# A change to a kernel

A Trainium2 kernel in raw Bass. Each change is traced through the code before it is run; then its result is given, and at the end why.

## The inputs

From the reference program:

~~~python
kernel_name = 'mk_metaformer_d1_conv_nchw128_r4_97de3a'
~~~

The reference program's inputs, by name, type and shape:

~~~text
x: float32 [8, 32, 16, 16]
L0_conv_freq_weights: float32 [32]
L0_conv_wq: float32 [32, 32]
L0_conv_bq: float32 [32]
L0_conv_wk: float32 [32, 32]
L0_conv_bk: float32 [32]
L0_conv_wv: float32 [32, 32]
L0_conv_bv: float32 [32]
L0_conv_wo: float32 [32, 32]
L0_conv_bo: float32 [32]
L0_ffn_gate_w: float32 [16, 32]
L0_ffn_gate_b: float32 [16]
L0_ffn_weight1: float32 [16, 33, 128]
L0_ffn_weight2: float32 [16, 129, 32]
~~~

## The kernel

This version passes the check below. Lines that stand in the diff are not repeated here, as marked.

~~~python
from contextlib import ExitStack
import numpy as np
import concourse.bass as bass
from concourse import mybir
B, C, H, W = 8, 32, 16, 16
N = H * W
GROUPS = 2
B4 = B // GROUPS
P = B4 * C
HALF = N // 2
# ... lines 11 to 27 stand in the diff
        out[name] = slice(at, at + width)
        at += width
# ... lines 30 to 37 stand in the diff
            where, width = columns(cols)
            tile = sb(name, [P, width])
            return tile, {k: tile[:, s] for k, s in where.items()}
        norm_tile, nw = unpack("norm_tile", NORM_COLS)
        proj_tile, pw = unpack("proj_tile", PROJ_COLS)
        gate_tile, gw = unpack("gate_tile", GATE_COLS)
        ffn_tile, fw = unpack("ffn_tile", FFN_COLS)
        ident = pw["ident"]
        x_sb = sb("x_sb", [P, GROUPS, N])
        eps = sb("eps", [P, 2])
        sq = sb("sq", [P, GROUPS, N])
        log_var = sb("log_var", [P, GROUPS, N])
        rstd = sb("rstd", [P, GROUPS, N])
        y = sb("y", [P, GROUPS, N])
# ... lines 52 to 65 stand in the diff
        ones_row = sb("ones_row", [1, N])
        top = sb("top", [P, K])
        neg_top = sb("neg_top", [P, 1])
        marked = sb("marked", [P, N])
        chosen = sb("chosen", [P, N])
        gexp = sb("gexp", [P, N])
        gsum = sb("gsum", [P, 1])
        grcp = sb("grcp", [P, 1])
        gprob = sb("gprob", [P, N])
        gprobT = sb("gprobT", [P, 2, P])
# ... lines 76 to 105 stand in the diff
        xc_done, sq_done, var_done = sem("xc_done"), sem("sq_done"), sem("var_done")
        log_done, rstd_done, y_done = sem("log_done"), sem("rstd_done"), sem("y_done")
        wvo_done, wvo_copied = sem("wvo_done"), sem("wvo_copied")
# ... lines 109 to 116 stand in the diff
        mark_done, chosen_done, gexp_done = sem("mark_done"), sem("chosen_done"), sem("gexp_done")
        grcp_done, gprob_done = sem("grcp_done"), sem("gprob_done")
        tok_done, tok_copied, gpT_done, gpT_copied = sem("tok_done"), sem("tok_copied"), sem("gpT_done"), sem("gpT_copied")
        pool_done, pool_copied, stack_done, stack_copied = sem("pool_done"), sem("pool_copied"), sem("stack_done"), sem("stack_copied")
        hid_done, gelu_done, eo_done, eo_copied = sem("hid_done"), sem("gelu_done"), sem("eo_done"), sem("eo_copied")
        tiled_done, tiled_copied, scat_done = sem("tiled_done"), sem("tiled_copied"), sem("scat_done")
        result_done, stored = sem("result_done"), sem("stored")
        x_cm = x.rearrange("(g b) c h w -> g (b c) (h w)", g=GROUPS)
        out_cm = out.rearrange("(g b) c h w -> g (b c) (h w)", g=GROUPS)
        block = ctx.enter_context(nc.Block())
        @block.sync
# ... lines 128 to 146 stand in the diff
            for g in range(GROUPS):
                act.wait_ge(var_done, g + 1)
                nc.scalar.activation(log_var[:, g, :], var_ps[g], ACT.Ln, bias=eps[:, 0:1]).then_inc(log_done, 1)
                act.wait_ge(log_done, g + 1)
                nc.scalar.activation(rstd[:, g, :], log_var[:, g, :], ACT.Exp, scale=-0.5).then_inc(rstd_done, 1)
# ... lines 152 to 202 stand in the diff
                                               ALU.mult, ALU.mult).then_inc(y_done, 1)
            for g in range(GROUPS):
# ... lines 205 to 251 stand in the diff
                                           ALU.mult, ALU.mult).then_inc(gprob_done, 1)
            dve.wait_ge(gpT_done, 1)
            nc.vector.tensor_copy(gprobT[:, :, :], gpT_ps).then_inc(gpT_copied, 1)
            dve.wait_ge(pool_done, 1)
            nc.vector.tensor_tensor(pooled[:, :], pool_ps, gw["own_batch"], ALU.mult).then_inc(pool_copied, 1)
            dve.wait_ge(stack_done, 1)
            nc.vector.tensor_tensor(pooled_bd[:, :, :, :], stack_ps,
# ... lines 259 to 267 stand in the diff
                dve.wait_ge(scat_done, g + 1)
                nc.vector.tensor_tensor(result[:, g, :], scat_ps[g], t[:, g, :], ALU.add).then_inc(result_done, 1)
# ... lines 270 to 301 stand in the diff
                        if g and h == 0:
                            pe.wait_ge(exp_done, 2 * (b4 + 1))
                        rows = slice(C * b4, C * (b4 + 1))
                        s = mm(score_ps[b4][:, h, :], q[rows, g, h * HALF:(h + 1) * HALF], k[rows, g, :],
                               start=True, stop=True)
# ... lines 307 to 335 stand in the diff
                if b >= 1:
# ... lines 337 to 349 stand in the diff
                last = mm(logit_ps, gw["gate"][:, g * P:(g + 1) * P], tn[:, g, :],
                          start=False, stop=(g == GROUPS - 1))
            last.then_inc(logit_done, 1)
            for g in range(GROUPS):
                for h in range(2):
                    last = nc.tensor.transpose(tok_ps[:, g, h, :], tn[:, g, h * HALF:(h + 1) * HALF], ident)
            last.then_inc(tok_done, 1)
            pe.wait_ge(gprob_done, 1)
            for h in range(2):
                last = nc.tensor.transpose(gpT_ps[:, h, :], gprob[:, h * HALF:(h + 1) * HALF], ident)
            last.then_inc(gpT_done, 1)
            pe.wait_ge(gpT_copied, 1)
            pe.wait_ge(tok_copied, 1)
            for g in range(GROUPS):
                rows = slice(g * B4 * E, (g + 1) * B4 * E)
                for h in range(2):
                    last = mm(pool_ps[:, rows], tn_tok[:, g, h, :], gprobT[:, h, rows],
                              start=(h == 0), stop=(h == 1))
            last.then_inc(pool_done, 1)
            pe.wait_ge(pool_copied, 1)
# ... lines 370 to 375 stand in the diff
                          pooled_bd[:, j, :, :].rearrange("p b e -> p (b e)"),
# ... lines 377 to 389 stand in the diff
                   start=True, stop=True).then_inc(scat_done, 1)
def block_diagonal(w):
    r, c = w.shape
    d = np.zeros((B4, r, B4, c), w.dtype)
    for b4 in range(B4):
        d[b4, :, b4, :] = w
    return d.reshape(B4 * r, B4 * c)
def packed(cols, parts):
    where, width = columns(cols)
    a = np.zeros((P, width), np.float32)
    for name, part in parts.items():
        a[0:part.shape[0], where[name]] = part
    return a
def kernel(x, L0_conv_freq_weights, L0_conv_wq, L0_conv_bq, L0_conv_wk, L0_conv_bk, L0_conv_wv, L0_conv_bv,
           L0_conv_wo, L0_conv_bo, L0_ffn_gate_w, L0_ffn_gate_b, L0_ffn_weight1, L0_ffn_weight2):
    import concourse.bacc as bacc
    from concourse.bass_utils import run_bass_kernel_spmd
    f = lambda a: np.asarray(a)
    eye = np.eye(C, dtype=np.float32)
    average = block_diagonal(np.full((C, C), 1.0 / C, np.float32))
    per_channel = lambda a: np.tile(f(a), B4).reshape(P, 1)
    row = np.arange(P)
    gate = np.zeros((P, GROUPS, GROUPS, B4 * E), np.float32)
    for g in range(GROUPS):
        gate[:, g, g, :] = block_diagonal(f(L0_ffn_gate_w).T)
    slot = np.zeros((E4, C, J, B, E4), np.float32)
    for e4 in range(E4):
        slot[e4, :, :, :, e4] = 1.0
    expert = np.zeros((J, E4, J, B, E4), np.float32)
    for e in range(E):
        expert[e // E4, e % E4, e // E4, :, e % E4] = 1.0
    w1, w2 = f(L0_ffn_weight1), f(L0_ffn_weight2)
    arrays = {
        "x": np.ascontiguousarray(f(x)),
        "norm_pack": packed(NORM_COLS, {
            "center": np.eye(P, dtype=np.float32) - average, "average": average,
            "freq": per_channel(L0_conv_freq_weights), "bq": per_channel(L0_conv_bq),
            "bk": per_channel(L0_conv_bk), "bv": per_channel(L0_conv_bv), "bo": per_channel(L0_conv_bo)}),
        "proj_pack": packed(PROJ_COLS, {
            "wq": block_diagonal(f(L0_conv_wq).T), "wk": block_diagonal(f(L0_conv_wk).T),
            "wv": block_diagonal(f(L0_conv_wv)), "wo": block_diagonal(f(L0_conv_wo).T),
            "ident": np.eye(P, dtype=np.float32)}),
        "gate_pack": packed(GATE_COLS, {
            "gate": gate.reshape(P, GROUPS * P), "gate_b": np.tile(f(L0_ffn_gate_b), B).reshape(1, P),
            "own_batch": (row[:, None] // C == (row[None, :] // E) % B4).astype(np.float32),
            "stack": np.tile(eye, (B4, B4)),
            "own_slot": slot.reshape(P, P),
            "own_rows": (row[:, None] // E == np.arange(GROUPS * P)[None, :] // C).astype(np.float32)}),
        "ffn_pack": packed(FFN_COLS, {
# ... lines 439 to 445 stand in the diff
    out = nc.dram_tensor("out", (B, C, H, W), F32, kind="ExternalOutput").ap()
    build(nc, *args, out)
    r = run_bass_kernel_spmd(nc, [arrays], core_ids=[0])
    return r.results[0]["out"]
~~~

## The check

Each version is built for the chip and then run in the instruction-level simulator with its race detector on. The run must end, and the outputs must be finite and agree with the reference within bounds. A version can fail by a data race, a semaphore race, a deadlock, NaN or inf, wrong values, a read of memory that it has not written, or a refusal by the build. The simulator fills memory that was never written with NaN and refuses most reads of bytes that still belong to an earlier tile.

## Change 1, to the kernel above

~~~diff
--- before.py
+++ after.py
@@ -11,17 +11,22 @@
 E, K, HID = 16, 8, 128
 E4 = P // C
 J = E // E4
+START_WARM = 6
 LN_C_EPS, LN_T_EPS = 1e-6, 1e-5
 SCALE = float(C) ** -0.5
+P_SCALE = 4096.0
+PARTS = 3
 NOT_A_LOGIT = float(np.finfo(np.float32).min)
 F32 = mybir.dt.float32
+BF16 = mybir.dt.bfloat16
+F16 = mybir.dt.float16
 ALU = mybir.AluOpType
 ACT = mybir.ActivationFunctionType
 AX = mybir.AxisListType
 NORM_COLS = {"center": P, "average": P, "freq": 1, "bq": 1, "bk": 1, "bv": 1, "bo": 1}
 PROJ_COLS = {"wq": P, "wk": P, "wv": P, "wo": P, "ident": P}
 GATE_COLS = {"gate": GROUPS * P, "gate_b": P, "own_batch": P, "stack": P, "own_slot": P, "own_rows": GROUPS * P}
-FFN_COLS = {"w1": J * HID, "w2": E * C, "b1": HID, "expert_of": P, "b2": E, "tiled_ident": GROUPS * P}
+FFN_COLS = {"w1": J * HID, "w2": E * C, "b1": HID, "expert_of": P, "row_expert": P, "b2": C, "tiled_ident": GROUPS * P}
 def columns(cols):
     at, out = 0, {}
     for name, width in cols.items():
@@ -30,8 +35,8 @@
     return out, at
 def build(nc, x, norm_pack, proj_pack, gate_pack, ffn_pack, out):
     with ExitStack() as ctx:
-        def sb(name, shape):
-            return ctx.enter_context(nc.sbuf_tensor(name, shape, F32))
+        def sb(name, shape, dtype=F32):
+            return ctx.enter_context(nc.sbuf_tensor(name, shape, dtype))
         def sem(name):
             return ctx.enter_context(nc.semaphore(name))
         def unpack(name, cols):
@@ -52,14 +57,19 @@
         q = sb("q", [P, GROUPS, N])
         k = sb("k", [P, GROUPS, N])
         wvo = sb("wvo", [P, P])
-        bv_wide = sb("bv_wide", [P, HALF])
-        v = sb("v", [P, GROUPS, 2, P])
+        bias_out = sb("bias_out", [P, 1])
+        x_bias = sb("x_bias", [P, GROUPS, N])
+        v = sb("v", [P, GROUPS, 2, B4, C])
+        v_rest = sb("v_rest", [P, GROUPS, 2, B4, C])
+        v_parts = sb("v_parts", [P, GROUPS, 2, B4, PARTS, C], BF16)
         neg_max = sb("neg_max", [P, B, 2])
         row_sum = sb("row_sum", [P, B, 2])
         row_rcp = sb("row_rcp", [P, B, 2])
         expd = sb("expd", [P, 3, 2, N])
-        probs = sb("probs", [P, 3, 2, N])
-        probsT = sb("probsT", [P, 2, 2, N])
+        p_hi = sb("p_hi", [P, 2, 2, N], F16)
+        p_lo = sb("p_lo", [P, 2, 2, N], F16)
+        attn_sum = sb("attn_sum", [P, GROUPS, 2, B4, C])
+        attn = sb("attn", [P, GROUPS, 2, B4, C])
         t = sb("t", [P, GROUPS, N])
         tn = sb("tn", [P, GROUPS, N])
         tn_tok = sb("tn_tok", [P, GROUPS, 2, P])
@@ -76,30 +86,34 @@
         pooled = sb("pooled", [P, P])
         pooled_bd = sb("pooled_bd", [P, J, B, E4])
         hidden = sb("hidden", [P, J, B, E4])
-        ffn_out = sb("ffn_out", [C, B, E])
+        ffn_out = sb("ffn_out", [P, B, J, E4])
         ffn_bd = sb("ffn_bd", [P, GROUPS * P])
         result = sb("result", [P, GROUPS, N])
+        warm = sb("warm", [P, 1], BF16)
         bank = [ctx.enter_context(nc.psum_tensor(f"bank{i}", [P, 512], F32)) for i in range(8)]
         xc_ps = [bank[6][:, 0:N], bank[7][:, 0:N]]
         var_ps = [bank[4][:, 0:N], bank[5][:, 0:N]]
         q_ps = [bank[6][:, 0:N], bank[7][:, 0:N]]
         k_ps = [bank[4][:, 0:N], bank[5][:, 0:N]]
         wvo_ps = bank[3][:, 0:P]
-        v_ps = [bank[2][:, 0:2 * P], bank[3][:, 0:2 * P]]
+        bias_ps = bank[3][:, P:P + 1]
+        v_ps = [bank[2][:, 0:2 * P], bank[5][:, 0:2 * P]]
         score_ps = [bank[i][:, :].rearrange("p (h m) -> p h m", h=2) for i in range(B4)]
         turn_ps = [bank[4 + i][:, :].rearrange("p (h n) -> p h n", h=2) for i in range(2)]
-        attn_ps = [bank[6][:, 0:N], bank[7][:, 0:N]]
-        xc2_ps = [bank[0][:, 0:N], bank[1][:, 0:N]]
-        var2_ps = [bank[2][:, 0:N], bank[3][:, 0:N]]
+        attn_ps = [bank[6 + i][:, 0:4 * PARTS * C].rearrange("p (b h s) -> p b h s", b=2, h=2) for i in range(2)]
+        back_ps = [bank[0][:, 0:N], bank[2][:, 0:N]]
+        xc2_ps = [bank[1][:, 0:N], bank[3][:, 0:N]]
+        var2_ps = [bank[0][:, 0:N], bank[2][:, 0:N]]
         logit_ps = bank[4][:, 0:N]
         tok_ps = bank[0][:, :].rearrange("p (g h c) -> p g h c", g=GROUPS, h=2)
         gpT_ps = bank[5][:, 0:2 * P].rearrange("p (h r) -> p h r", h=2)
         pool_ps = bank[2][:, 0:P]
         stack_ps = bank[3][:, 0:P].rearrange("p (b j e) -> p j b e", b=B, j=J)
         hid_ps = bank[4][:, 0:P]
-        eo_ps = bank[5][0:C, 0:P]
+        eo_ps = bank[5][:, 0:P]
         tiled_ps = bank[6][:, 0:GROUPS * P]
         scat_ps = [bank[0][:, 0:N], bank[1][:, 0:N]]
+        warm_ps = bank[7]
         x_in = [sem(f"x_in{g}") for g in range(GROUPS)]
         norm_in, proj_in, gate_in, ffn_in = sem("norm_in"), sem("proj_in"), sem("gate_in"), sem("ffn_in")
         ready = sem("ready")
@@ -109,8 +123,10 @@
         qp_done, kp_done, vp_done = sem("qp_done"), sem("kp_done"), sem("vp_done")
         q_done, k_done, v_done = sem("q_done"), sem("k_done"), sem("v_done")
         score_done, max_done, exp_done = sem("score_done"), sem("max_done"), sem("exp_done")
-        rcp_done, probs_done = sem("rcp_done"), sem("probs_done")
-        turn_done, turned, attn_done = sem("turn_done"), sem("turned"), sem("attn_done")
+        rcp_done, bias_done = sem("rcp_done"), sem("bias_done")
+        turn_done, hi_done, lo_done, attn_done = sem("turn_done"), sem("hi_done"), sem("lo_done"), sem("attn_done")
+        split_step, split_done, x_bias_done = sem("split_step"), sem("split_done"), sem("x_bias_done")
+        summed, scaled, back_done = sem("summed"), sem("scaled"), sem("back_done")
         t_done, xc2_done, sq2_done, var2_done = sem("t_done"), sem("xc2_done"), sem("sq2_done"), sem("var2_done")
         log2_done, rstd2_done, tn_done = sem("log2_done"), sem("rstd2_done"), sem("tn_done")
         logit_done, top_done, neg_done = sem("logit_done"), sem("top_done"), sem("neg_done")
@@ -128,19 +144,34 @@
         def _(sp):
             sp.dma_start(x_sb[:, 0, :], x_cm[0]).then_inc(x_in[0], 16)
             sp.dma_start(x_sb[:, 1, :], x_cm[1]).then_inc(x_in[1], 16)
+            sp.dma_start(proj_tile[:, :], proj_pack).then_inc(proj_in, 16)
             sp.dma_start(gate_tile[:, :], gate_pack).then_inc(gate_in, 16)
+            sp.dma_start(ffn_tile[:, :], ffn_pack).then_inc(ffn_in, 16)
             sp.wait_ge(result_done, 1)
             sp.dma_start(out_cm[0], result[:, 0, :]).then_inc(stored, 16)
-            sp.wait_ge(result_done, 2)
-            sp.dma_start(out_cm[1], result[:, 1, :]).then_inc(stored, 16)
             sp.wait_ge(stored, 16 * GROUPS)
+        @block.gpsimd
+        def _(pool):
+            def step(ins, n):
+                ins.then_inc(split_step, 1)
+                pool.wait_ge(split_step, n)
+            pool.wait_ge(bias_done, 1)
+            pool.wait_ge(x_in[0], 16)
+            pool.wait_ge(x_in[1], 16)
+            for g in range(GROUPS):
+                pool.wait_ge(v_done, g + 1)
+                part = [v_parts[:, g, :, :, s, :] for s in range(PARTS)]
+                step(nc.gpsimd.tensor_copy(part[0], v[:, g]), 3 * g + 1)
+                step(nc.gpsimd.tensor_tensor(v_rest[:, g], v[:, g], part[0], ALU.subtract), 3 * g + 2)
+                step(nc.gpsimd.tensor_copy(part[1], v_rest[:, g]), 3 * g + 3)
+                nc.gpsimd.tensor_tensor(part[2], v_rest[:, g], part[1], ALU.subtract).then_inc(split_done, 1)
+            nc.gpsimd.tensor_scalar(x_bias[:, :, :], x_sb[:, :, :], bias_out[:, :], 1.0, ALU.add,
+                                    ALU.mult).then_inc(x_bias_done, 1)
         @block.scalar
         def _(act):
             act.dma_start(norm_tile[:, :], norm_pack).then_inc(norm_in, 16)
-            act.dma_start(proj_tile[:, :], proj_pack).then_inc(proj_in, 16)
-            act.dma_start(ffn_tile[:, :], ffn_pack).then_inc(ffn_in, 16)
             nc.scalar.preload_act_table_set("natural_log_exp_and_others")
-            act.wait_ge(ready, 1)
+            act.wait_ge(ready, 3)
             for g in range(GROUPS):
                 act.wait_ge(xc_done, g + 1)
                 nc.scalar.activation(sq[:, g, :], xc_ps[g], ACT.Square).then_inc(sq_done, 1)
@@ -152,51 +183,62 @@
             for g in range(GROUPS):
                 act.wait_ge(kp_done, g + 1)
                 nc.scalar.activation(k[:, g, :], k_ps[g], ACT.Identity, bias=nw["bk"]).then_inc(k_done, 1)
+            for g in range(GROUPS):
+                act.wait_ge(vp_done, g + 1)
+                nc.scalar.copy(v[:, g].rearrange("p h b c -> p (h b c)"), v_ps[g]).then_inc(v_done, 1)
             def exponentials(b):
                 act.wait_ge(max_done, b + 1)
                 if b >= 3:
-                    act.wait_ge(probs_done, b - 2)
+                    act.wait_ge(turn_done, b - 2)
                 for h in range(2):
                     nc.scalar.activation(expd[:, b % 3, h, :], score_ps[b % B4][:, h, :], ACT.Exp,
                                          bias=neg_max[:, b, h:h + 1],
                                          accum_out=row_sum[:, b, h:h + 1]).then_inc(exp_done, 1)
-            def evacuate_turned(b):
+            def high_part(b):
                 act.wait_ge(turn_done, b + 1)
                 if b >= 2:
                     act.wait_ge(attn_done, b - 1)
-                nc.scalar.copy(probsT[:, b % 2, :, :], turn_ps[b % 2]).then_inc(turned, 1)
+                nc.scalar.activation(p_hi[:, b % 2], turn_ps[b % 2], ACT.Identity,
+                                     scale=P_SCALE).then_inc(hi_done, 1)
+            def square(g):
+                act.wait_ge(xc2_done, g + 1)
+                nc.scalar.activation(sq[:, g, :], xc2_ps[g], ACT.Square).then_inc(sq2_done, 1)
+            def inverse_deviation(g):
+                act.wait_ge(var2_done, g + 1)
+                nc.scalar.activation(log_var[:, g, :], var2_ps[g], ACT.Ln, bias=eps[:, 1:2]).then_inc(log2_done, 1)
+                act.wait_ge(log2_done, g + 1)
+                nc.scalar.activation(rstd[:, g, :], log_var[:, g, :], ACT.Exp, scale=-0.5).then_inc(rstd2_done, 1)
             for b in range(B + 1):
                 if b < B:
                     exponentials(b)
                 if b >= 1:
-                    evacuate_turned(b - 1)
-            for g in range(GROUPS):
-                act.wait_ge(xc2_done, g + 1)
-                nc.scalar.activation(sq[:, g, :], xc2_ps[g], ACT.Square).then_inc(sq2_done, 1)
-                act.wait_ge(var2_done, g + 1)
-                nc.scalar.activation(log_var[:, g, :], var2_ps[g], ACT.Ln, bias=eps[:, 1:2]).then_inc(log2_done, 1)
-                act.wait_ge(log2_done, g + 1)
-                nc.scalar.activation(rstd[:, g, :], log_var[:, g, :], ACT.Exp, scale=-0.5).then_inc(rstd2_done, 1)
+                    high_part(b - 1)
+            square(0)
+            inverse_deviation(0)
+            square(1)
+            inverse_deviation(1)
             act.wait_ge(neg_done, 1)
+            act.wait_ge(mark_done, 1)
             nc.scalar.activation(gexp[:, :], logit_ps, ACT.Exp, bias=neg_top[:, :],
                                  accum_out=gsum[:, :]).then_inc(gexp_done, 1)
-            nc.scalar.preload_act_table(ACT.Gelu)
             act.wait_ge(tok_done, 1)
             nc.scalar.copy(tn_tok[:, :, :, :], tok_ps).then_inc(tok_copied, 1)
+            nc.scalar.preload_act_table(ACT.Gelu)
             act.wait_ge(hid_done, 1)
             nc.scalar.activation(hidden[:, :, :, :].rearrange("p j b e -> p (j b e)"), hid_ps,
                                  ACT.Gelu).then_inc(gelu_done, 1)
+            act.wait_ge(result_done, 2)
+            act.dma_start(out_cm[1], result[:, 1, :]).then_inc(stored, 16)
         @block.vector
         def _(dve):
-            nc.vector.memset(eps[:, 0:1], LN_C_EPS)
+            nc.vector.memset(warm[:, :], 0.0).then_inc(ready, 1)
+            nc.vector.memset(eps[:, 0:1], LN_C_EPS).then_inc(ready, 1)
             nc.vector.memset(eps[:, 1:2], LN_T_EPS).then_inc(ready, 1)
             nc.vector.memset(ones_row[:, :], 1.0).then_inc(ready, 1)
-            nc.vector.memset(bv_wide[:, :], 0.0).then_inc(ready, 1)
-            dve.wait_ge(norm_in, 16)
-            dve.wait_ge(ready, 3)
-            nc.vector.tensor_scalar(bv_wide[:, :], bv_wide[:, :], nw["bv"], None, ALU.add).then_inc(ready, 1)
             dve.wait_ge(wvo_done, 1)
             nc.vector.tensor_copy(wvo[:, :], wvo_ps).then_inc(wvo_copied, 1)
+            dve.wait_ge(norm_in, 16)
+            nc.vector.tensor_scalar(bias_out[:, :], bias_ps, nw["bo"], None, ALU.add).then_inc(bias_done, 1)
             for g in range(GROUPS):
                 dve.wait_ge(rstd_done, g + 1)
                 nc.vector.scalar_tensor_tensor(y[:, g, :], xc_ps[g], nw["freq"], rstd[:, g, :],
@@ -205,47 +247,66 @@
                 dve.wait_ge(qp_done, g + 1)
                 nc.vector.tensor_scalar(q[:, g, :], q_ps[g], nw["bq"], SCALE, ALU.add,
                                         ALU.mult).then_inc(q_done, 1)
-                dve.wait_ge(vp_done, g + 1)
-                nc.vector.tensor_copy(v[:, g, :, :].rearrange("p h c -> p (h c)"), v_ps[g]).then_inc(v_done, 1)
             def row_maxima(b):
                 dve.wait_ge(score_done, b + 1)
                 nc.vector.tensor_reduce(neg_max[:, b, :], score_ps[b % B4], AX.X, ALU.max,
                                         negate=True).then_inc(max_done, 1)
-            def normalise(b):
-                dve.wait_ge(exp_done, 2 * (b + 1))
-                nc.vector.reciprocal(row_rcp[:, b, :], row_sum[:, b, :]).then_inc(rcp_done, 1)
-                dve.wait_ge(rcp_done, b + 1)
-                if b >= 3:
-                    dve.wait_ge(turn_done, b - 2)
-                nc.vector.tensor_scalar(probs[:, b % 3, 0, :], expd[:, b % 3, 0, :],
-                                        row_rcp[:, b, 0:1], None, ALU.mult)
-                nc.vector.tensor_scalar(probs[:, b % 3, 1, :], expd[:, b % 3, 1, :],
-                                        row_rcp[:, b, 1:2], None, ALU.mult).then_inc(probs_done, 1)
+            def low_part(b):
+                dve.wait_ge(hi_done, b + 1)
+                nc.vector.scalar_tensor_tensor(p_lo[:, b % 2].rearrange("p m n -> p (m n)"),
+                                               turn_ps[b % 2].rearrange("p m n -> p (m n)"), P_SCALE,
+                                               p_hi[:, b % 2].rearrange("p m n -> p (m n)"),
+                                               ALU.mult, ALU.subtract).then_inc(lo_done, 1)
+            def combine(pair):
+                g, bs = 2 * pair // B4, slice(2 * pair % B4, 2 * pair % B4 + 2)
+                batches = slice(2 * pair, 2 * pair + 2)
+                dve.wait_ge(exp_done, 4 * (pair + 1))
+                nc.vector.reciprocal(row_rcp[:, batches, :], row_sum[:, batches, :]).then_inc(rcp_done, 1)
+                dve.wait_ge(attn_done, 2 * (pair + 1))
+                for b in range(2):
+                    ins = nc.vector.tensor_reduce(attn_sum[:, g, :, bs.start + b, :],
+                                                  attn_ps[pair % 2][:, b].rearrange("p h (s c) -> p h c s", s=PARTS),
+                                                  AX.X, ALU.add)
+                ins.then_inc(summed, 1)
+                dve.wait_ge(summed, pair + 1)
+                dve.wait_ge(rcp_done, pair + 1)
+                for b in range(2):
+                    ins = nc.vector.tensor_tensor(
+                        attn[:, g, :, bs.start + b, :], attn_sum[:, g, :, bs.start + b, :],
+                        row_rcp[:, 2 * pair + b, :].unsqueeze(2).to_broadcast([P, 2, C]), ALU.mult)
+                ins.then_inc(scaled, 1)
             def add_residual(g):
-                dve.wait_ge(attn_done, B4 * (g + 1))
-                nc.vector.scalar_tensor_tensor(t[:, g, :], attn_ps[g], nw["bo"], x_sb[:, g, :],
-                                               ALU.add, ALU.add).then_inc(t_done, 1)
+                dve.wait_ge(back_done, g + 1)
+                dve.wait_ge(x_bias_done, 1)
+                nc.vector.scalar_tensor_tensor(t[:, g, :], back_ps[g], 1.0 / P_SCALE, x_bias[:, g, :],
+                                               ALU.mult, ALU.add).then_inc(t_done, 1)
+            def normalise(g):
+                dve.wait_ge(rstd2_done, g + 1)
+                nc.vector.tensor_tensor(tn[:, g, :], xc2_ps[g], rstd[:, g, :], ALU.mult).then_inc(tn_done, 1)
             row_maxima(0)
             for b in range(B):
                 if b + 1 < B:
                     row_maxima(b + 1)
-                normalise(b)
-            add_residual(0)
-            dve.wait_ge(rstd2_done, 1)
-            nc.vector.tensor_tensor(tn[:, 0, :], xc2_ps[0], rstd[:, 0, :], ALU.mult).then_inc(tn_done, 1)
+                low_part(b)
+                if b in (3, 5):
+                    combine((b - 3) // 2)
+                if b == 6:
+                    add_residual(0)
+                    combine(2)
+            normalise(0)
+            combine(3)
             add_residual(1)
-            dve.wait_ge(rstd2_done, 2)
-            nc.vector.tensor_tensor(tn[:, 1, :], xc2_ps[1], rstd[:, 1, :], ALU.mult).then_inc(tn_done, 1)
+            normalise(1)
             dve.wait_ge(logit_done, 1)
             nc.vector.max(top[:, :], logit_ps).then_inc(top_done, 1)
             dve.wait_ge(top_done, 1)
             nc.vector.tensor_scalar(neg_top[:, :], top[:, 0:1], -1.0, None, ALU.mult).then_inc(neg_done, 1)
-            dve.wait_ge(gexp_done, 1)
             nc.vector.match_replace(marked[:, :], top[:, :], logit_ps, NOT_A_LOGIT).then_inc(mark_done, 1)
-            nc.vector.reciprocal(grcp[:, :], gsum[:, :]).then_inc(grcp_done, 1)
             dve.wait_ge(mark_done, 1)
             nc.vector.tensor_scalar(chosen[:, :], marked[:, :], NOT_A_LOGIT, None,
                                     ALU.is_equal).then_inc(chosen_done, 1)
+            dve.wait_ge(gexp_done, 1)
+            nc.vector.reciprocal(grcp[:, :], gsum[:, :]).then_inc(grcp_done, 1)
             dve.wait_ge(chosen_done, 1)
             dve.wait_ge(grcp_done, 1)
             nc.vector.scalar_tensor_tensor(gprob[:, :], gexp[:, :], grcp[:, :], chosen[:, :],
@@ -259,9 +320,10 @@
                                     gw["own_slot"].rearrange("p (j b e) -> p j b e", j=J, b=B),
                                     ALU.mult).then_inc(stack_copied, 1)
             dve.wait_ge(eo_done, 1)
-            nc.vector.tensor_tensor(ffn_out[:, :, :], eo_ps.rearrange("o (e b) -> o b e", b=B),
-                                    fw["b2"][0:C, :].unsqueeze(1).to_broadcast([C, B, E]),
-                                    ALU.add).then_inc(eo_copied, 1)
+            nc.vector.tensor_tensor(ffn_out[:, :, :, :].rearrange("p b j e -> p j b e"),
+                                    eo_ps.rearrange("p (j b e) -> p j b e", j=J, b=B),
+                                    gw["own_slot"].rearrange("p (j b e) -> p j b e", j=J, b=B),
+                                    ALU.mult).then_inc(eo_copied, 1)
             dve.wait_ge(tiled_done, 1)
             nc.vector.tensor_tensor(ffn_bd[:, :], tiled_ps, gw["own_rows"], ALU.mult).then_inc(tiled_copied, 1)
             for g in range(GROUPS):
@@ -270,32 +332,41 @@
         @block.tensor
         def _(pe):
             mm = nc.tensor.matmul
+            def keep_warm(n):
+                for _ in range(n):
+                    mm(warm_ps[:, :], warm[:, :].to_broadcast([P, P]), warm[:, :].to_broadcast([P, 512]),
+                       start=True, stop=True)
+            pe.wait_ge(ready, 1)
+            keep_warm(START_WARM)
             pe.wait_ge(norm_in, 16)
             for g in range(GROUPS):
                 pe.wait_ge(x_in[g], 16)
                 mm(xc_ps[g], nw["center"], x_sb[:, g, :], start=True, stop=True).then_inc(xc_done, 1)
             pe.wait_ge(proj_in, 16)
+            mm(bias_ps, pw["wo"], nw["bv"], start=True, stop=True)
             mm(wvo_ps, pw["wv"], pw["wo"], start=True, stop=True).then_inc(wvo_done, 1)
             for g in range(GROUPS):
                 pe.wait_ge(sq_done, g + 1)
                 mm(var_ps[g], nw["average"], sq[:, g, :], start=True, stop=True).then_inc(var_done, 1)
-            pe.wait_ge(ready, 4)
-            pe.wait_ge(wvo_copied, 1)
             for g in range(GROUPS):
                 pe.wait_ge(y_done, g + 1)
                 mm(q_ps[g], pw["wq"], y[:, g, :], start=True, stop=True).then_inc(qp_done, 1)
                 mm(k_ps[g], pw["wk"], y[:, g, :], start=True, stop=True).then_inc(kp_done, 1)
-                for h in range(2):
-                    vh = v_ps[g][:, h * P:(h + 1) * P]
-                    mm(vh, y[:, g, h * HALF:(h + 1) * HALF], wvo[:, :], start=True, stop=False)
-                    last = mm(vh, bv_wide[:, :], pw["wo"], start=False, stop=True)
+            def values(g):
+                pe.wait_ge(wvo_copied, 1)
+                if g == 1:
+                    pe.wait_ge(k_done, 2)
+                for h in range(2):
+                    last = mm(v_ps[g][:, h * P:(h + 1) * P], y[:, g, h * HALF:(h + 1) * HALF], wvo[:, :],
+                              start=True, stop=True)
                 last.then_inc(vp_done, 1)
             def scores(pair):
                 g = 2 * pair // B4
                 pe.wait_ge(q_done, g + 1)
                 pe.wait_ge(k_done, g + 1)
                 if pair == 1:
-                    pe.wait_ge(v_done, 2)
+                    pe.wait_ge(v_done, 1)
+                    pe.wait_ge(bias_done, 1)
                 for h in range(2):
                     for b in (2 * pair, 2 * pair + 1):
                         b4 = b % B4
@@ -307,29 +378,48 @@
                         if h == 1:
                             s.then_inc(score_done, 1)
             def turn(b):
-                pe.wait_ge(probs_done, b + 1)
+                pe.wait_ge(exp_done, 2 * (b + 1))
+                if b == 1:
+                    pe.wait_ge(v_done, 2)
                 if b >= 2:
-                    pe.wait_ge(turned, b - 1)
+                    pe.wait_ge(lo_done, b - 1)
                 for h in range(2):
                     for m in range(2):
                         last = nc.tensor.transpose(turn_ps[b % 2][:, m, h * HALF:(h + 1) * HALF],
-                                                   probs[:, b % 3, h, m * HALF:(m + 1) * HALF], ident)
+                                                   expd[:, b % 3, h, m * HALF:(m + 1) * HALF], ident)
                 last.then_inc(turn_done, 1)
             def attend(b):
-                g, b4 = b // B4, b % B4
-                pe.wait_ge(turned, b + 1)
-                cols = slice(C * b4, C * (b4 + 1))
-                for m in range(2):
-                    last = mm(attn_ps[g][cols, :], v[:, g, m, cols], probsT[:, b % 2, m, :],
-                              start=(m == 0), stop=(m == 1))
+                g, b4, pair = b // B4, b % B4, b // 2
+                if b % B4 == 0:
+                    pe.wait_ge(split_done, g + 1)
+                if b % 2 == 0 and pair >= 2:
+                    pe.wait_ge(summed, pair - 1)
+                pe.wait_ge(lo_done, b + 1)
+                for h in range(2):
+                    terms = [(part, m) for m in range(2) for part in (p_hi, p_lo)]
+                    for i, (part, m) in enumerate(terms):
+                        last = mm(attn_ps[pair % 2][:, b % 2, h, :],
+                                  part[:, b % 2, m, h * HALF:(h + 1) * HALF],
+                                  v_parts[:, g, m, b4].rearrange("p s c -> p (s c)"),
+                                  start=(i == 0), stop=(i == len(terms) - 1))
                 last.then_inc(attn_done, 1)
+            def turn_back(g):
+                pe.wait_ge(scaled, 2 * (g + 1))
+                pe.wait_ge(exp_done, 2 * B4 + 2 * (1 if g == 0 else 3))
+                for h in range(2):
+                    last = nc.tensor.transpose(back_ps[g][:, h * HALF:(h + 1) * HALF],
+                                               attn[:, g, h].rearrange("p b c -> p (b c)"), ident)
+                last.then_inc(back_done, 1)
             def centre(g):
                 pe.wait_ge(t_done, g + 1)
+                pe.wait_ge(exp_done, 2 * B4 + 2 * (2 if g == 0 else 4))
                 mm(xc2_ps[g], nw["center"], t[:, g, :], start=True, stop=True).then_inc(xc2_done, 1)
             def variance(g):
                 pe.wait_ge(sq2_done, g + 1)
                 mm(var2_ps[g], nw["average"], sq[:, g, :], start=True, stop=True).then_inc(var2_done, 1)
             scores(0)
+            values(0)
+            values(1)
             scores(1)
             for b in range(B):
                 turn(b)
@@ -337,13 +427,18 @@
                     attend(b - 1)
                 if b in (1, 3):
                     scores(b // 2 + 2)
+                if b == 6:
+                    turn_back(0)
+                if b == 7:
+                    centre(0)
             attend(B - 1)
-            pe.wait_ge(exp_done, 2 * B)
-            centre(0)
             variance(0)
+            turn_back(1)
             centre(1)
             variance(1)
             pe.wait_ge(gate_in, 16)
+            pe.wait_ge(ready, 4)
+            pe.wait_ge(lo_done, B)
             mm(logit_ps, gw["gate_b"][0:1, :], ones_row[:, :], start=True, stop=False)
             for g in range(GROUPS):
                 pe.wait_ge(tn_done, g + 1)
@@ -370,6 +465,8 @@
             mm(bank[3][:, 0:P], gw["stack"], pooled[:, :], start=True, stop=True).then_inc(stack_done, 1)
             pe.wait_ge(ffn_in, 16)
             mm(hid_ps, fw["b1"][0:E, :], fw["expert_of"][0:E, :], start=True, stop=False, skip_group_check=True)
+            mm(tiled_ps, fw["row_expert"][0:E, :], fw["b2"][0:E, :].unsqueeze(1).to_broadcast([E, B, C]),
+               start=True, stop=False)
             pe.wait_ge(stack_copied, 1)
             for j in range(J):
                 last = mm(hid_ps[:, j * B * E4:(j + 1) * B * E4], fw["w1"][:, j * HID:(j + 1) * HID],
@@ -377,13 +474,14 @@
                           start=False, stop=(j == J - 1), skip_group_check=True)
             last.then_inc(hid_done, 1)
             pe.wait_ge(gelu_done, 1)
-            for e in range(E):
-                last = mm(eo_ps[:, e * B:(e + 1) * B], fw["w2"][:, e * C:(e + 1) * C],
-                          hidden[:, e // E4, :, e % E4], start=True, stop=True)
+            for j in range(J):
+                cols = slice(j * B * E4, (j + 1) * B * E4)
+                last = mm(eo_ps[:, cols], fw["w2"][:, j * P:(j + 1) * P],
+                          hidden[:, j, :, :].rearrange("p b e -> p (b e)"), start=True, stop=True)
             last.then_inc(eo_done, 1)
             pe.wait_ge(eo_copied, 1)
-            mm(tiled_ps, ffn_out[:, :, :].rearrange("o b e -> o (b e)"), fw["tiled_ident"][0:C, :],
-               start=True, stop=True).then_inc(tiled_done, 1)
+            mm(tiled_ps, ffn_out[:, :, :, :].rearrange("p b j e -> p (b j e)"), fw["tiled_ident"],
+               start=False, stop=True).then_inc(tiled_done, 1)
             pe.wait_ge(tiled_copied, 1)
             for g in range(GROUPS):
                 mm(scat_ps[g], ffn_bd[:, g * P:(g + 1) * P], gprob[:, :],
@@ -439,7 +537,8 @@
             "w1": w1[:, 0:C, :].reshape(J, E4, C, HID).transpose(1, 2, 0, 3).reshape(P, J * HID),
             "w2": w2[:, 0:HID, :].transpose(1, 0, 2).reshape(HID, E * C),
             "b1": w1[:, C, :], "expert_of": expert.reshape(E, P),
-            "b2": w2[:, HID, :].T, "tiled_ident": np.tile(eye, (1, B))}),
+            "row_expert": np.tile(np.eye(E, dtype=np.float32), (1, B)),
+            "b2": w2[:, HID, :], "tiled_ident": np.tile(eye, (E4, B))}),
     }
     nc = bacc.Bacc("TRN2", target_bir_lowering=False, num_devices=1)
     args = [nc.dram_tensor(n, a.shape, F32, kind="ExternalInput").ap() for n, a in arrays.items()]
~~~

### Trace

1. The hunks, in diff order.
 - Constants and dtypes; FFN_COLS gains `row_expert` and `b2` becomes C wide.
 - SBUF: `bias_out`, `x_bias`, `v_rest`, `v_parts`, `p_hi`, `p_lo`, `attn_sum`, `attn`, `warm`; `ffn_out` is reshaped.
 - PSUM: `bias_ps` in bank 3, `v_ps[1]` in bank 5, `back_ps` in banks 0/2, `xc2_ps` in 1/3, `var2_ps` in 0/2, `warm_ps` in 7.
 - Semaphores: `hi_done`, `lo_done`, `split_*`, `summed`, `scaled`, `back_done`, `bias_done`, `x_bias_done`.
 - Sync takes more loads; a gpsimd block is new; ScalarE copies v and makes `p_hi`, and stores output 1.
 - VectorE makes `p_lo`, `combine`, and a changed residual; TensorE gets warm matmuls, new attention, `turn_back`, and a new expert tail. Host packing follows.

2. Start. `ready` rises only on VectorE: warm 1, eps 2 and 3, ones_row 4. TensorE waits 1 for warm, ScalarE waits 3 for both eps columns, and TensorE waits 4 before `gate_b`. Each count covers its bytes. The warm matmuls write bank 7 before `xc_ps[1]`, and the Trainium skill (TensorE: Matmul & The Clock Gate) states that matmuls start and complete in program order.

3. Does `bias_ps` race with its neighbours? Its matmul precedes the `wvo_done` matmul on TensorE; `start=True` of the latter clears bits, not column 128. VectorE waits `wvo_done`, then `norm_in`, reads, and raises `bias_done`. Bank 3 is next written by `scores(1)`, behind `pe.wait_ge(bias_done, 1)`.

4. v projection. `values(0)` writes unused bank 2. `values(1)` writes bank 5 after `k_done` 2, so `k_ps[1]` has been read. ScalarE copies v after both k evacuations. `scores(1)` takes bank 2 after `v_done` 1, and `turn(1)` takes bank 5 after `v_done` 2. `turn(0)` takes bank 4 behind the `k_done` 1 of `scores(0)`. ScalarE needs `vp_done`, which TensorE raises after only k/q waits and `wvo_copied`: no cycle.

5. GpSimd. All operands are SBUF. The step counts are 1, 2, 3, then 4, 5, 6, each waited by pool, so `v_rest` and parts 0 and 1 are complete before part 2, whose completion raises `split_done`. `x_bias` waits `bias_done` and both `x_in`. Its [P,1] scalar has a writer. Views `v_parts[:, g, :, :, s, :]` and `v[:, g]` are both [128,2,4,32].

6. Attention buffers. `exponentials(3)` reuses `expd[0]` after `turn_done` 1; `exponentials(7)` reuses slot 1 after `turn_done` 5, which is `turn(4)`. `high_part(2)` waits `attn_done` 1, and `high_part(7)` waits 6, meaning `attend(5)`. `low_part` waits `hi_done` b+1, which both protects `p_lo` by chaining and keeps ScalarE and VectorE off one bank. `turn(2)` waits `lo_done` 1; `turn(7)` waits 6. Bank 4/5 reuse is covered.

7. Does the schedule lock?
 - TensorE b=1: `turn(1)`, `attend(0)` (lo 1, split 1), then `scores(2)` (exp 4). VectorE reaches `row_maxima(4)` at b=3 and `row_maxima(6)` at b=5; `scores(3)` is issued at TensorE b=3.
 - VectorE b=3: `combine(0)` wants `attn_done` 2, given at TensorE b=2. b=5: `combine(1)` wants 4, given at TensorE b=4. TensorE b=5 `attend(4)` wants `summed` 1; b=7 `attend(6)` wants 2.
 - TensorE b=6: `turn_back(0)` wants `scaled` 2 from VectorE b=5. VectorE b=6 then takes `low_part(6)` (ScalarE b=7), `add_residual(0)` and `combine(2)`. TensorE b=7 `centre(0)` wants `t_done` 1.
 - Last: `attend(7)`, `variance(0)`, giving ScalarE `rstd2_done` 1, VectorE `normalise(0)`, `combine(3)`, `scaled` 4, `turn_back(1)`, `centre(1)`. No wait points backwards.

8. PSUM reuse late. `back_ps[0]`, bank 0, waits exp_done 8+2=10 (batch 4); `xc2_ps[0]`, bank 1, waits 12; `back_ps[1]`, bank 2, waits 14; `xc2_ps[1]`, bank 3, waits 16. Each is the last reader. `variance(g)` overwrites `back_ps[g]` after `centre(g)` has waited `t_done`. Attention bank 6 is rewritten by pair 2 after `summed` 1, bank 7 by pair 3 after `summed` 2. Q evacuations are covered by `q_done` in `scores(0)` and `scores(2)`.

9. Do the values survive? `turn_ps` holds [key, query], so `part` as stationary and `v_parts` as moving give [query, (s c)], 96 columns; four regions use 384 of 512. Groups in a bank run one after another, so clearing bits harms no open group. Pair 3 gives g=1, bs.start=2. The reduce sums three parts per c. Row sums are unscaled, and 1/4096 is applied at the residual. exp is at most 1, so `p_hi` is at most 4096, inside fp16. High and low fp16 halves with three bf16 parts keep nearly fp32 accuracy. The bias through wo is constant because probabilities sum to 1: `wo.T @ bv` plus `bo` matches the old route.

10. Is fp16 against bf16 in one matmul accepted? Both are 2-byte; the Trainium skill does not say anything against mixing them. That stays a small risk, as does a bf16 output from a GpSimd subtract.

11. Gating tail. Logit bank 4 waits `lo_done` 8. VectorE max and match_replace read it, and ScalarE `gexp` waits `mark_done`, so the two readers are serial. VectorE then waits `gexp_done` before `gsum` and `gprob`. `tok_ps` bank 0 follows `tn_done` 1; `gpT_ps` bank 5 follows `lo_done` 8; pool bank 2 and stack bank 3 follow `tn_done` 2.

12. Expert tail. J=4, so each j matmul fills 32 columns, 128 in all. Rows are (e4, o), masked by `own_slot`; the (b j e) view gives row b*16+e, and `tiled_ident` [128,256] sums the e4 blocks. `row_expert` gives r%16, `b2` is [16,32] broadcast to [16,8,32], 256 elements. Bank 6 keeps its bits between this `start=True` and the final `start=False`, as nothing else starts there; `combine(2)` had read it before `scaled` 4. The matmul's 3-D moving operand against a 2-D output has equal counts; a stricter builder shape test is a residual doubt.

13. Store. `stored` gets 16 from each of two queues, and its sole wait is for 32, the full total. Output 1 is issued after `result_done` 2.

14. Forecast. Nothing certain fails. The riskiest new access is TensorE overwriting the turn banks while ScalarE and VectorE read them; `pe.wait_ge(lo_done, b - 1)`, with `low_part` behind `hi_done`, closes it. What remains is builder acceptance of steps 10 and 12. A pass is expected.

Verdict before the run: it passes the check (chance of passing: 84 in 100).

### Result

The version passed the check.

## Why change 1 passed

A near version deadlocked:

~~~text
DeadlockException: Deadlock detected!
simulate(): machine quiescent with 23 timeline(s) still parked — deadlock:
  Core 0: DVE waits for ACT, ACT waits for PE, PE waits for DVE.
  Core 0: DVE is stuck at I-245 (TensorScalarPtr, kernel.py:257): hi_done (Sem127
~~~

From that version to this one:

~~~diff
--- before.py
+++ after.py
@@ -212,8 +212,7 @@
                 if b < B:
                     exponentials(b)
-                if b == B - 1:
-                    square(0)
                 if b >= 1:
                     high_part(b - 1)
+            square(0)
             inverse_deviation(0)
             square(1)
~~~

The tightest place is ScalarE's order at the end of its batch loop. `square(0)` waits `xc2_done` 1. `centre(0)` raises it on TensorE at b=7, behind `attend(6)`, which waits `lo_done` 7, and behind `t_done` 1. Both come from VectorE at b=6: `low_part(6)` first, then `add_residual(0)`. `low_part(6)` waits `hi_done` 7, which only `high_part(6)` on ScalarE raises.

In this version `high_part(b - 1)` runs through b=8 and `square(0)` follows the loop, so `hi_done` reaches 8 before ScalarE waits on the centring.

The near version put `square(0)` ahead of `high_part(6)` at b = B - 1. ScalarE then waited for TensorE, TensorE for VectorE, and VectorE for ScalarE. The message gives that ring and names DVE stuck on `hi_done`. TensorE's parked wait is likely `pe.wait_ge(lo_done, b + 1)` in `attend(6)`, as the printed part names none.

The deciding rule comes from the code, with the message agreeing: each engine's list runs in order, so a wait must not stand ahead of the increment that its own producer needs.

The trace in hindsight. The forecast was right. Step 7 decided it: it walked all three engines through b=6 and b=7, with `low_part(6)` fed from ScalarE at b=7 and `centre(0)` after it. It did not spell out that `square(0)` comes after `high_part(6)` and `high_part(7)`, though that placement is what the near version breaks. Step 10 rested on a guess about fp16 with bf16 operands and a bf16 GpSimd output, and step 12 on the builder's shape test. The result settles these doubts for the build and the simulator; a chip was not run.

To carry over. When work of the next phase is moved into the last trips of a software-pipelined loop, follow its wait through every engine and check that no producer in that chain still needs an instruction issued later on the waiting engine.
